# A change to a kernel

A Trainium2 kernel in raw Bass. Each change is traced through the code before it is run; then its result is given, and at the end why.

## The inputs

The reference program's inputs, by name, type and shape:

~~~text
L0_attn_x: float32 [4, 1024, 128]
L0_attn_Wq: float32 [128, 128]
L0_attn_Wk: float32 [128, 128]
L0_attn_Wv: float32 [128, 128]
L0_attn_Wo: float32 [128, 128]
L0_attn_W_down_kv: float32 [128, 32]
L0_attn_W_up_k: float32 [32, 128]
L0_attn_W_up_v: float32 [32, 128]
L0_ffn_w_router: float32 [128, 8]
L0_ffn_fc1_w: float32 [8, 128, 256]
L0_ffn_fc2_w: float32 [8, 128, 128]
L0_ffn_gate_w: float32 [128, 256]
L0_ffn_up_w: float32 [128, 256]
L0_ffn_down_w: float32 [256, 128]
~~~

## The kernel

This version passes the check below. Parts that the changes do not touch are left out, as marked.

~~~python
from contextlib import ExitStack
import numpy as np
import concourse.bass as bass
from concourse import mybir
F32 = mybir.dt.float32
BF16 = mybir.dt.bfloat16
I32 = mybir.dt.int32
U32 = mybir.dt.uint32
ALU = mybir.AluOpType
ACT = mybir.ActivationFunctionType
AX_X = mybir.AxisListType.X
P = 128
HEADS = 16
HD = 8
CLAMP = 10000.0
DECAY_RATE = 0.01 * 0.01
# ... lines 17 to 19 left out
NPART = 3
TERMS = NPART * NPART * HD
def shape_constants(S, D):
    pos = np.arange(S, dtype=np.float64) - S // 2
    rows = np.stack([np.exp(-DECAY_RATE * pos), np.exp(DECAY_RATE * pos)]).astype(np.float32)
    j, i = np.arange(P)[:, None].astype(np.float64), np.arange(P)[None, :].astype(np.float64)
    diag = np.exp(-2 * DECAY_RATE * np.maximum(j - i, 0.0))
    head_sum = np.zeros((P, 32))
    head_sum[np.arange(D), np.arange(D) // HD] = 1.0
    lane = np.tile(np.arange(8, dtype=np.float64), (P, 4))
    pack = np.concatenate([np.eye(P), diag, head_sum, lane, np.ones((P, 1))], axis=1).astype(np.float32)
    c = np.arange(2 * S - P, dtype=np.float64)[None, :]
    band = np.exp(-DECAY_RATE * np.abs(c - j - (S - P))).astype(np.float32)
    return rows, pack, band
def block_kernel(nc, x, Wq, Wk, Wv, Wo, Wd, Wuk, Wuv, Wr, fc1, fc2, gate_w, up_w, down_w,
                 decay_rows, const_pack, decay_band, out):
    B, S, D = x.shape
    L = Wd.shape[1]
    E, _, F2 = fc1.shape
    F = F2 // 2
    NT = S // P
    HALF = S // 2
    CT = HALF // P
    PAIRS = B * HEADS // 2
    PPB = HEADS // 2
    NCH = B * 2
    NE = E + gate_w.shape[1] // F
    SCALE = float(np.float32(1.0) / (np.sqrt(np.float32(D)) + np.float32(1e-8)))
    NORM_LIMIT = (SCORE_LIMIT / SCALE) ** 2
    assert D == P and HEADS * HD == P and F == P and S == 1024 and PPB == NT and NE == E + 2
# ... lines 50 to 52 left out
    parts_dram = nc.dram_tensor("parts_dram", (2, NPART, B * P, 2 * S), BF16, kind="Internal").ap()
    raw_dram = nc.dram_tensor("raw_dram", (2, B * P, S), F32, kind="Internal").ap()
    with ExitStack() as ctx:
        def sb(name, shape, dt=F32):
            return ctx.enter_context(nc.sbuf_tensor(name, shape, dt))
        def sem(name):
            return ctx.enter_context(nc.semaphore(name))
        xT = sb("xT", [P, B * S])
        attn_pair = xT[:, :].rearrange("t (p g c d) -> t p g c d", p=PAIRS, g=4, c=CT)
        attn_chunk = xT[:, :].rearrange("t (b x h c d) -> t b h c x d", b=B, x=HEADS, h=2, c=CT)
        qT = sb("qT", [P, B * S])
        kT = sb("kT", [P, B * S])
        qkT = (qT, kT)
        V_all = sb("V_all", [P, PAIRS, NT, 2 * HD])
        stacks = sb("stacks", [P, 3 * 2 * 2 * 2 * S], BF16)
        sv = stacks[:, :].rearrange("r (u k h v s) -> r u k h v s", u=3, k=2, h=2, v=2)
        probs = sb("probs", [P, 6, S])
        stage = sb("stage", [P, 2, NPART, 2 * S], BF16)
        ptmp = sb("ptmp", [P, 2, S])
        rows_sb = sb("rows_sb", [P, 2, S])
        cpk = sb("cpk", [P, const_pack.shape[1]])
        Vring = sb("Vring", [P, 3, NT, 2, 32])
        osb = sb("osb", [P, HALF])
        rec = sb("rec", [P, 16])
        Wq_sb = sb("Wq_sb", [P, D])
        Wkv_sb = sb("Wkv_sb", [P, 3, D])
# ... lines 79 to 85 stand in the diff
        test = sb("test", [P, 8])
        testv = sb("testv", [P, 3 * NCH])
        flag = sb("flag", [1, 1], I32)
        Wo_sb = sb("Wo_sb", [P, D])
        Wr_sb = sb("Wr_sb", [P, E])
        late = stage[:, :, :, :].rearrange("p k a s -> p (k a s)").bitcast(F32)
        up_sb = late[:, 0:NE * 2 * F].rearrange("p (e n) -> p e n", e=NE)
        dn_sb = late[:, NE * 2 * F:NE * (2 * F + D)].rearrange("p (e n) -> p e n", e=NE)
        small = sb("small", [P, 512])
        ident = cpk[:, 0:P]
        diag_fix = cpk[:, P:2 * P]
        head_sum = cpk[:, 2 * P:2 * P + 32]
        lane8 = cpk[:, 2 * P + 32:2 * P + 64]
        ones = cpk[:, 2 * P + 64:2 * P + 65]
        x_tok = probs[:, 0:B, :]
        gflat = stacks[:, :].bitcast(F32)
        g_qk = gflat[0:HD, 0:4 * S].rearrange("d (k h s) -> d k h s", k=2, h=2)
        g_band = gflat[:, 4 * S:4 * S + 2 * S - P]
        g_q = gflat[0:HD, 6 * S:6 * S + P]
        g_scores, g_probs, g_pT = probs[:, 0, :], probs[:, 1, :], probs[:, 2, :]
# ... lines 106 to 112 stand in the diff
        ps = ctx.enter_context(nc.psum_tensor("ps", [P, 8, HALF], F32))
        bank = [ps[:, n, :] for n in range(8)]
        slot = [ps[:, 2 * n:2 * n + 2, :].rearrange("p a b -> p (a b)") for n in range(3)]
        s_pack, s_rows, s_wkv, s_wq, s_late = (sem(n) for n in ("pack_loaded", "rows_loaded", "wkv_loaded", "wq_loaded", "late_loaded"))
        s_x = [sem(f"x_loaded{b}") for b in range(B)]
        wkv_added, fold_done, fold_copied = sem("wkv_added"), sem("fold_done"), sem("fold_copied")
        xT_ready, xT_copied = sem("xT_ready"), sem("xT_copied")
# ... lines 120 to 126 stand in the diff
        pool_stored = [sem("pool_stored_q"), sem("pool_stored_k")]
        pairs_stored = sem("pairs_stored")
        stack_loaded = [sem(f"stack_loaded{u}") for u in range(3)]
        scores_ready, diag_done = sem("scores_ready"), sem("diag_done")
        score_slots_free, prob_slots_free, exp_done = sem("score_slots_free"), sem("prob_slots_free"), sem("exp_done")
        v_copied, o_evacuated, o_turned, rec_done, o_kept = (sem(n) for n in ("v_copied", "o_evacuated", "o_turned", "rec_done", "o_kept"))
        g_raw, g_loaded, g_band_in, g_dve, g_pe, g_act = (sem(n) for n in ("g_raw", "g_loaded", "g_band_in", "g_dve", "g_pe", "g_act"))
        apart_ticks = sem("apart_ticks")
        attn_done = sem("attn_done")
        c_x = [sem("chunk_x0"), sem("chunk_x1")]
        c_a, c_aT, c_aTk, c_wo, c_y = (sem(n) for n in ("a_gathered", "a_turned", "a_kept", "wo_ready", "y_done"))
        c_lgk, pool_const, ln_chain, ln2_chain, route_chain = (sem(n) for n in ("logits_kept", "pool_const", "ln_chain", "ln2_chain", "route_chain"))
        c_var, c_rstd, c_xn, c_xnT, c_xnTk, c_lg = (sem(n) for n in ("var_done", "rstd_done", "xn_done", "xn_turned", "xn_kept", "logits_ready"))
        c_gap, c_exp, c_w = sem("gap_done"), sem("gap_exp"), sem("route_done")
        e_up, e_silu, e_hid, e_dn, e_part, e_acc = (sem(n) for n in ("up_ready", "silu_done", "hidden_done", "down_ready", "part_done", "acc_done"))
        c_shared, c_var2, c_rstd2, c_out = sem("shared_done"), sem("var2_done"), sem("rstd2_done"), sem("out_done")
        c_store = [sem("stored0"), sem("stored1")]
        block = ctx.enter_context(nc.Block())
        BODY_PAIRS = 3
        TPP = 2 * NT
        TPB = BODY_PAIRS * TPP
# ... lines 148 to 154 stand in the diff
            eng.sem_inc(apart_ticks, 1)
        class Chain:
            def __init__(self, eng, s, per_call):
                self.eng, self.s, self.per_call = eng, s, per_call
            def start(self, call, offset=0):
                self.base, self.k = call * self.per_call + offset, 0
            def link(self, ins, wait=True):
                self.k += 1
                ins.then_inc(self.s, 1)
                if wait:
                    self.eng.wait_ge(self.s, self.base + self.k)
# ... lines 166 to 181 left out
        def _(sp):
            sp.dma_start(cpk[:, :], const_pack).then_inc(s_pack, 16)
# ... lines 184 to 188 left out
            sp.dma_start(Wq_sb[:, :], Wq).then_inc(s_wq, 16)
            for b in range(B):
                sp.dma_start(x_tok[:, b, :].rearrange("p (t d) -> p t d", t=NT), x_tiles[b]).then_inc(s_x[b], 16)
            for v in range(2):
                sp.dma_start(rows_sb[:, v, :], decay_rows[v:v + 1, :].to_broadcast([P, S])).then_inc(s_rows, 16)
# ... lines 194 to 216 stand in the diff
                        apart(sp)
                        sp.wait_ge(pairs_stored, i * 3 + (u + 1))
                        load_pair(i * 3 + u, u)
                for p in range(TAIL, PAIRS):
# ... lines 221 to 227 stand in the diff
                    sp.dma_start(raw_dram[n].rearrange("(b r) s -> r b s", b=B),
                                 qkT[n][:, :].rearrange("r (b s) -> r b s", b=B)).then_inc(g_raw, 16)
                sp.wait_ge(g_raw, 32)
                with sp.Fori(0, PAIRS) as p:
                    sp.wait_ge(g_dve, p * (16 * G_LINKS) + 1)
                    for n in range(2):
                        sp.dma_start(g_qk[:, n, :, :],
                                     raw_dram[n, bass.ds(p * 2 * HD, 2 * HD), :].rearrange("(h d) s -> d h s", h=2)).then_inc(g_loaded, 16)
            sp.wait_ge(stage_stored, 32)
            sp.dma_start(up_sb[:, 0:E, :], fc1.rearrange("e h n -> h e n")).then_inc(s_late, 16)
            sp.dma_start(dn_sb[:, 0:E, :], fc2.rearrange("e i h -> i e h")).then_inc(s_late, 16)
# ... lines 239 to 245 stand in the diff
                sp.dma_start(x_res[q].rearrange("p (t d) -> p t d", t=CT),
                             x_rows[bass.ds(c * HALF, HALF), :].rearrange("(t p) d -> p t d", p=P)).then_inc(c_x[q], 16)
            def chunk_store(c, q):
                sp.wait_ge(c_out, c + 1)
                sp.dma_start(out_rows[bass.ds(c * HALF, HALF), :].rearrange("(t p) d -> p t d", p=P),
                             outb[q].rearrange("p (t d) -> p t d", t=CT)).then_inc(c_store[q], 16)
            for q in range(2):
                sp.sem_inc(c_store[q], 16)
            chunk_io(0, 0, True)
            chunk_io(1, 1, True)
            with sp.Fori(0, NCH // 2 - 1) as i:
                for q in range(2):
                    chunk_io(i * 2 + (q + 2), q, False)
                    chunk_store(i * 2 + q, q)
            for q in range(2):
                chunk_store(NCH - 2 + q, q)
            for q in range(2):
# ... lines 263 to 299 stand in the diff
            def gather(c, b, q):
                if b is not None:
                    pool.wait_ge(c_xnTk, c)
                nc.gpsimd.tensor_copy(a_chunk[q].rearrange("t (o c h d) -> t o c h d", o=1, c=CT, h=HEADS),
                                      attn_chunk[:, bass.ds(0 if b is None else b, 1), q, :, :, :]).then_inc(c_a, 1)
# ... lines 305 to 313 stand in the diff
                    pool.wait_ge(e_part, c * E + (e + 1))
                    if e:
                        pool.wait_ge(e_acc, c * E + e)
# ... lines 317 to 331 stand in the diff
                                            (wfold[:, 2, :], bank[4][:, 0:P]), (wfold[:, 3, :], bank[5][:, 0:P]))):
                act.wait_ge(fold_done, n + 1)
                nc.scalar.activation(dst, src, ACT.Copy).then_inc(fold_copied, 1)
            for b in range(B):
                for h in range(2):
                    act.wait_ge(xT_ready, 2 * b + h + 1)
                    nc.scalar.activation(xT[:, b * S + h * HALF:b * S + (h + 1) * HALF], bank[h], ACT.Copy).then_inc(xT_copied, 1)
                for h in range(2):
                    if b:
                        act.wait_ge(norm_ready, 2 * b + h - 1)
                    for n in range(2):
                        act.wait_ge(qk_ready, 4 * b + 2 * h + n + 1)
                        src = bank[2 + 2 * h + n]
                        nc.scalar.activation(qkT[n][:, b * S + h * HALF:b * S + (h + 1) * HALF], src, ACT.Copy)
                        k = n * NCH + 2 * b + h
                        nc.scalar.activation(sq[:, h, n, :], src, ACT.Square, accum_out=sums[:, k:k + 1]).then_inc(qk_kept, 1)
                for h in range(2):
# ... lines 349 to 351 left out
                    k = 2 * NCH + 2 * b + h
                    nc.scalar.activation(sqv.rearrange("p (w t e) -> p w t e", w=PPB, t=CT),
                                         V_all[:, b * PPB:(b + 1) * PPB, CT * h:CT * (h + 1), :], ACT.Square,
# ... lines 355 to 357 left out
            with act.If(fits >= P):
                with act.Fori(0, ROUNDS) as i:
                    for m in range(TPB):
# ... lines 361 to 363 left out
                        nc.scalar.activation(probs[:, m % 6, :], slot[m % 3], ACT.Exp, scale=SCALE).then_inc(score_slots_free, 1)
                for m in range(TAIL * TPP, TILES):
# ... lines 366 to 368 left out
                    nc.scalar.activation(probs[:, m % 6, :], slot[m % 3], ACT.Exp, scale=SCALE).then_inc(score_slots_free, 1)
            with act.Else():
                with act.Fori(0, PAIRS * 2 * NT) as n:
# ... lines 372 to 374 left out
            def keep_a(c, q):
                act.wait_ge(c_aT, c + 1)
                nc.scalar.activation(aT[q], bank[6], ACT.Copy).then_inc(c_aTk, 1)
            def keep_x(c, q):
                act.wait_ge(c_xnT, c + 1)
                nc.scalar.activation(xnT[q], bank[6], ACT.Copy).then_inc(c_xnTk, 1)
            def step(c, b, q, last):
                for e in range(NE):
                    act.wait_ge(e_up, c * NE + (e + 1))
                    nc.scalar.activation(silu[e % 2], bank[e % 2], ACT.Silu).then_inc(e_silu, 1)
                    if e == 2 and not last:
                        keep_a(c + 1, 1 - q)
                    if e == 7 and not last:
# ... lines 388 to 398 stand in the diff
            pe.wait_ge(s_pack, 16)
            pe.wait_ge(wkv_added, 1)
            nc.tensor.transpose(bank[2][:, 0:P], Wkv_sb[:, 2, :], ident).then_inc(fold_done, 1)
            pe.wait_ge(fold_copied, 1)
            mm(bank[3][0:L, 0:P], Wd_sb[:, :], wfold[:, 0, :], start=True, stop=True).then_inc(fold_done, 1)
            pe.wait_ge(fold_copied, 2)
            for n in range(2):
                mm(bank[4 + n][:, 0:P], wfold[0:L, 1, :], Wu_sb[:, n, :], start=True, stop=True).then_inc(fold_done, 1)
            pe.wait_ge(fold_copied, 4)
            pe.wait_ge(s_wq, 16)
            for b in range(B):
                pe.wait_ge(s_x[b], 16)
                if b:
                    pe.wait_ge(xT_copied, 2 * b)
                for h in range(2):
                    for t in range(CT):
                        last = nc.tensor.transpose(bank[h][:, t * P:(t + 1) * P],
                                                   x_tok[:, b, (h * CT + t) * P:(h * CT + t + 1) * P], ident)
                    last.then_inc(xT_ready, 1)
                for h in range(2):
                    pe.wait_ge(xT_copied, 2 * b + h + 1)
                    if b:
                        pe.wait_ge(qk_kept, 4 * (b - 1) + 2 * h + 2)
                    rhs = xT[:, b * S + h * HALF:b * S + (h + 1) * HALF]
                    mm(bank[2 + 2 * h], Wq_sb[:, :], rhs, start=True, stop=True).then_inc(qk_ready, 1)
                    mm(bank[3 + 2 * h], wfold[:, 2, :], rhs, start=True, stop=True).then_inc(qk_ready, 1)
                for h in range(2):
                    if b or h:
                        pe.wait_ge(v_kept, 2 * b + h)
                    for t in range(CT):
                        k = b * S + (h * CT + t) * P
# ... lines 430 to 439 stand in the diff
            pe.wait_ge(flag_ready, 1)
            fits = pe.value_load(flag[0:1, 0:1], min_val=0, max_val=P)
            with pe.If(fits >= P):
                def score_tile(i, m):
                    u, kt, h = (m // TPP) % BODY_PAIRS, (m % TPP) // 2, m % 2
                    if m % TPP == 0:
                        pe.wait_ge(stack_loaded[u], (i + m // TPB) * LOADS + LOADS)
                    pe.wait_ge(score_slots_free, i * TPB + (m + 1))
                    cuts = sorted({0, kt * P, HALF, S})
                    for lo, hi in zip(cuts, cuts[1:]):
                        v = 0 if lo >= kt * P else 1
                        last = mm(slot[m % 3][:, lo:hi], sv[:, u, 1, h, v, kt * P:(kt + 1) * P], sv[:, u, 0, h, v, lo:hi],
                                  start=True, stop=True)
                    last.then_inc(scores_ready, 1)
                def output_group(i, g):
                    u, kt = (g // NT) % BODY_PAIRS, g % NT
                    if kt == 0:
                        pe.wait_ge(v_copied, i * BODY_PAIRS + (g // NT + 1))
                        if g:
                            pe.wait_ge(o_evacuated, i * BODY_PAIRS + g // NT)
                    pe.wait_ge(score_slots_free, i * TPB + (2 * g + 2 + FREE0))
                    for h in range(2):
                        for qh in range(2):
                            r = 32 * (2 * h + qh)
                            last = mm(bank[6][r:r + 32, :], Vring[:, u, kt, h, :],
                                      probs[:, (2 * g + h) % 6, qh * HALF:(qh + 1) * HALF], start=(kt == 0), stop=(kt == NT - 1))
                    last.then_inc(prob_slots_free, 1)
                def turn_output(i, p):
                    pe.wait_ge(o_evacuated, i * BODY_PAIRS + (p + 1))
# ... lines 469 to 515 left out
            def project(c, q, first=False):
                pe.wait_ge(c_aTk, c + 1)
                if not first:
                    pe.wait_ge(c_lgk, c)
                for t in range(CT):
                    last = mm(bank[7][:, t * P:(t + 1) * P], aT[q][:, t * P:(t + 1) * P], Wo_sb[:, :], start=True, stop=True)
                last.then_inc(c_wo, 1)
# ... lines 523 to 533 left out
            def up(c, q, e):
                pe.wait_ge(e_hid, c * NE + (e + 1))
                if e == 0:
                    pe.wait_ge(c_xnTk, c + 1)
                mm(bank[e % 2], up_sb[:, e, 0:F], xnT[q], start=True, stop=True)
                mm(bank[2 + e % 2], up_sb[:, e, F:2 * F], xnT[q], start=True, stop=True).then_inc(e_up, 1)
            def down(c, e):
                pe.wait_ge(e_hid, c * NE + (e + 3))
                if e == 0:
                    pe.wait_ge(c_shared, c + 1)
                elif e >= 2:
                    pe.wait_ge(e_part, c * E + (e - 1))
                for t in range(CT):
                    last = mm(bank[4 + e % 2][:, t * P:(t + 1) * P], hid[e % 2][:, t * P:(t + 1) * P], dn_sb[:, e, :], start=True, stop=True)
                last.then_inc(e_dn, 1)
            def down_shared(c):
                pe.wait_ge(e_hid, c * NE + (NE + 2))
                pe.wait_ge(e_part, c * E + (E - 1))
                for t in range(CT):
                    mm(bank[4][:, t * P:(t + 1) * P], hid[0][:, t * P:(t + 1) * P], dn_sb[:, E, :], start=True, stop=False)
                    last = mm(bank[4][:, t * P:(t + 1) * P], hid[1][:, t * P:(t + 1) * P], dn_sb[:, E + 1, :], start=False, stop=True)
                last.then_inc(e_dn, 1)
            def step(c, b, q, last):
# ... lines 557 to 569 stand in the diff
                        if e == 6:
                            turn_x(c + 1, 1 - q)
                down_shared(c)
            turn_a(0, 0, first=True)
# ... lines 574 to 584 stand in the diff
            dve.wait_ge(s_wkv, 80)
            tt(Wkv_sb[:, 2, :], Wkv_sb[:, 0, :], Wkv_sb[:, 1, :], ALU.add).then_inc(wkv_added, 1)
            for u in range(3):
# ... lines 588 to 596 stand in the diff
                    nc.vector.tensor_copy(V_all[:, b * PPB:(b + 1) * PPB, CT * h:CT * (h + 1), :].rearrange("p w t e -> p t w e"),
# ... lines 598 to 627 stand in the diff
            link(ts(test[0:32, 0:1], testv[0:32, 2:3], NORM_LIMIT, None, ALU.is_le))
            dve.wait_ge(v_squared, 2 * B)
            dve.wait_ge(qk_kept, 4 * B)
            link(ts(testv[:, :], sums[:, :], SUM_LIMIT, None, ALU.is_le))
            link(nc.vector.tensor_reduce(test[:, 1:2], testv[:, :], AX_X, ALU.min))
            tt(test[:, 2:3], test[:, 0:1], test[:, 1:2], ALU.mult).then_inc(test_ready, 1)
# ... lines 634 to 637 left out
            with dve.If(fits >= P):
                def copy_v(i, p):
                    nc.vector.tensor_copy(Vring[:, p % 3, :, :, 0:HD],
                                          V_all[:, bass.ds(i * BODY_PAIRS + p, 1), :, :].rearrange("r o t (h d) -> r (o t) h d", h=2)).then_inc(v_copied, 1)
                def fix_diagonal(i, m):
                    kt = (m % TPP) // 2
                    dve.wait_ge(scores_ready, i * TPB + (m + 1))
                    d = slot[m % 3][:, kt * P:(kt + 1) * P]
                    tt(d, d, diag_fix, ALU.mult).then_inc(diag_done, 1)
                def evacuate(i, p):
                    dve.wait_ge(prob_slots_free, (i * BODY_PAIRS + (p + 1)) * NT + FREE0)
                    nc.vector.tensor_copy(osb[:, :], bank[6]).then_inc(o_evacuated, 1)
                def normalise(i, p):
                    dve.wait_ge(o_turned, i * BODY_PAIRS + (p + 1))
                    o = bank[7].rearrange("t (c g r) -> t g c r", c=CT, g=4)
                    rv = rec[:, :].rearrange("t (g c) -> t g c", g=4)
                    nc.vector.reciprocal(rv, o[:, :, :, HD]).then_inc(rec_done, 1)
                    dve.wait_ge(rec_done, i * BODY_PAIRS + (p + 1))
                    tt(attn_pair[:, bass.ds(i * BODY_PAIRS + p, 1), :, :, :].rearrange("t o g c d -> t (o g c) d"),
# ... lines 657 to 666 stand in the diff
                        copy_v(i, p + 1)
                dve.sem_inc(score_slots_free, FREE0)
                dve.sem_inc(prob_slots_free, FREE0)
                copy_v(0, 0)
                for m in range(7):
                    fix_diagonal(0, m)
# ... lines 673 to 677 left out
                evacuate(0, PAIRS - 1)
                normalise(0, PAIRS - 1)
                dve.wait_ge(o_kept, PAIRS)
                dve.sem_inc(attn_done, 1)
            with dve.Else():
                dve.wait_ge(g_band_in, 16)
                dve.sem_inc(g_dve, 1)
                chain = Chain(dve, g_dve, G_LINKS)
                with dve.Fori(0, PAIRS) as p:
                    dve.wait_ge(g_loaded, p * 32 + 32)
# ... lines 688 to 706 left out
                dve.sem_inc(attn_done, 1)
            ln = Chain(dve, ln_chain, 2)
            ln2 = Chain(dve, ln2_chain, 2)
# ... lines 710 to 723 left out
            def ln1_statistics(c, i, q):
# ... lines 725 to 727 left out
                tt(y_pre[q], bank[7], x_res[q], ALU.add).then_inc(c_y, 1)
                dve.wait_ge(c_y, c + 1)
                statistics(ln, y_pre[q], stats, mv, var, c_var)
            def ln1_rows(c, q):
                dve.wait_ge(c_rstd, c + 1)
                normal_rows(xn[q], y_pre[q], mv, rstd).then_inc(c_xn, 1)
            def route(c, q):
                rt.start(c)
                dve.wait_ge(c_lg, c + 1)
                nc.vector.tensor_copy(logits, bank[7][:, 0:CT * E].rearrange("t (c e) -> t c e", c=CT)).then_inc(c_lgk, 1)
# ... lines 738 to 741 left out
                rt.link(last)
                tt(gap, top8[:, :, 1], top8[:, :, 0], ALU.subtract).then_inc(c_gap, 1)
                for t in range(CT):
                    last = nc.vector.max_index(top_i[:, t, :], top8[:, t, :], logits[:, t, :])
                rt.link(last)
                rt.link(nc.vector.tensor_copy(idx_f, top_i))
                lanes = lane8.rearrange("t (c e) -> t c e", c=CT)
                tt(eq1, lanes, idx_f[:, :, 0:1].to_broadcast([P, CT, E]), ALU.is_equal)
                tt(eq2, lanes, idx_f[:, :, 1:2].to_broadcast([P, CT, E]), ALU.is_equal)
                dve.wait_ge(c_exp, c + 1)
                rt.link(ts(w2, gexp, 1.0, None, ALU.add))
                rt.link(nc.vector.reciprocal(w1, w2))
                rt.link(tt(w2, gexp, w1, ALU.mult))
                tt(eq1, eq1, w1.unsqueeze(2).to_broadcast([P, CT, E]), ALU.mult)
                rt.link(tt(eq2, eq2, w2.unsqueeze(2).to_broadcast([P, CT, E]), ALU.mult))
                rt.link(tt(weights[q], eq1, eq2, ALU.add))
                rt.end()
            def hidden(c, e):
                dve.wait_ge(e_silu, c * NE + (e + 1))
                tt(hid[e % 2], silu[e % 2], bank[2 + e % 2], ALU.mult).then_inc(e_hid, 1)
            def weigh(c, q, e):
                dve.wait_ge(e_dn, c * (E + 1) + (e + 1))
                if e >= 2:
# ... lines 765 to 774 stand in the diff
                    if not last:
                        if e == 3:
# ... lines 777 to 787 stand in the diff
                normal_rows(outb[q], outb[q], mv2, rstd2).then_inc(c_out, 1)
            dve.sem_inc(c_shared, 1)
# ... lines 790 to 800 stand in the diff
    import concourse.bacc as _bacc
    from concourse.bass_utils import run_bass_kernel_spmd as _run
    nc = _bacc.Bacc("TRN2", target_bir_lowering=False, num_devices=1)
    shape = inputs["L0_attn_x"].shape
    consts = dict(zip(("decay_rows", "const_pack", "decay_band"), shape_constants(shape[1], shape[2])))
    arrays, args = {}, []
    for name, a in [(n, inputs[n]) for n in _INS] + list(consts.items()):
        a = np.ascontiguousarray(a)
# ... lines 809 to 814 left out
~~~

## The check

Each version is built for the chip and then run in the instruction-level simulator with its race detector on. The run must end, and the outputs must be finite and agree with the reference within bounds. A version can fail by a data race, a semaphore race, a deadlock, NaN or inf, wrong values, a read of memory that it has not written, or a refusal by the build. The simulator fills memory that was never written with NaN and refuses most reads of bytes that still belong to an earlier tile. The race detector takes semaphore waits and drains, with what follows from them, as order. Queue order serves between TensorE's matmuls and transposes, except in the row-tile case below; on another engine it does not order a compute instruction's write after an earlier compute instruction's read, whatever the distance. It also counts as data races, when nothing orders them, two engines on one PSUM bank and 32-partition quadrant, reads included; two matmuls from different row tiles of one tiling mode into one bank and quadrant; and two Pool instructions in which different Q7 cores both read or both write the same 16 partitions, the cores being counted from each operand's start partition. A wait on an engine's compute instruction covers its earlier compute instructions. Most reads of SBUF or PSUM bytes last written under another tensor's name are refused, padding included.

## Change 1, to the kernel above

~~~diff
--- before.py
+++ after.py
@@ -79,7 +79,8 @@
         Wd_sb = sb("Wd_sb", [P, L])
         Wu_sb = sb("Wu_sb", [L, 2, D])
         wfold = sb("wfold", [P, 4, D])
-        sq = ptmp[:, :, :].rearrange("p a (k s) -> p a k s", k=2)
+        sq = sb("sq", [P, 2, 2, HALF], BF16)
+        head_sum_h = sb("head_sum_h", [P, 32], BF16)
         sqv = osb[:, :]
         sums = sb("sums", [P, 3 * NCH])
         nmax = sb("nmax", [64, NCH])
@@ -106,7 +107,9 @@
         g_stat = test[:, 4:8]
         NB = HALF
         ev = [gflat[:, n * NB:(n + 1) * NB] for n in range(22)]
-        x_res, a_chunk, y_pre, xn, xnT, outb = (ev[2 * n:2 * n + 2] for n in range(6))
+        x_res = [ptmp[:, 0, q * NB:(q + 1) * NB] for q in range(2)]
+        a_chunk = [ptmp[:, 1, q * NB:(q + 1) * NB] for q in range(2)]
+        y_pre, xn, xnT, outb = (ev[2 * n:2 * n + 2] for n in range(4))
         silu, hid, part_e = (ev[12 + 2 * n:14 + 2 * n] for n in range(3))
         aT = ev[18:20]
         acc = ev[20:22]
@@ -120,7 +123,8 @@
         qk_ready, qk_kept = sem("qk_ready"), sem("qk_kept")
         v_ready, v_kept, v_squared = sem("v_ready"), sem("v_kept"), sem("v_squared")
         norm_ready, norm_maxed = sem("norm_ready"), sem("norm_maxed")
-        prep_chain, stage_ready, stage_stored = sem("prep_chain"), sem("stage_ready"), sem("stage_stored")
+        prep_chain, stage_stored = sem("prep_chain"), sem("stage_stored")
+        stage_ready = [sem("stage_ready_q"), sem("stage_ready_k")]
         test_ready, test_summed, flag_ready = sem("test_ready"), sem("test_summed"), sem("flag_ready")
         pad_zeroed = sem("pad_zeroed")
         pool_chain = sem("pool_chain")
@@ -148,7 +152,7 @@
         ROUNDS = (PAIRS - 2) // BODY_PAIRS
         TAIL = ROUNDS * BODY_PAIRS
         FREE0 = 3
-        LOADS = 2 * 9 * 16
+        LOADS = 2 * NPART * 16
         TILES = PAIRS * TPP
         G_LINKS = 9
         def apart(eng):
@@ -194,23 +198,23 @@
             sp.dma_start(Wo_sb[:, :], Wo).then_inc(s_late, 16)
             sp.dma_start(Wr_sb[:, :], Wr).then_inc(s_late, 16)
             for n in range(2):
-                sp.wait_ge(stage_ready, n + 1)
+                sp.wait_ge(stage_ready[n], 1)
                 sp.dma_start(parts_dram[n, :, 0:P, :].rearrange("a r s -> r a s"), stage[:, n, :, :]).then_inc(stage_stored, 16)
             def load_pair(p, u):
                 for a in range(NPART):
-                    for b in range(NPART):
-                        r = (a * NPART + b) * HD
-                        for n, part in ((0, a), (1, b)):
-                            src = parts_dram[n, part, bass.ds(p * 2 * HD, 2 * HD), :].rearrange("(h d) s -> d h s", h=2)
-                            dst = sv[r:r + HD, u, n, :, :, :].rearrange("r h v s -> r h (v s)")
-                            sp.dma_start(dst, src).then_inc(stack_loaded[u], 16)
+                    rows = slice(a * NPART * HD, (a + 1) * NPART * HD)
+                    q_part = parts_dram[0, a, bass.ds(p * 2 * HD, 2 * HD), :].rearrange("(o h d) s -> o d h s", o=1, h=2)
+                    k_parts = parts_dram[1, :, bass.ds(p * 2 * HD, 2 * HD), :].rearrange("b (h d) s -> b d h s", h=2)
+                    for n, src in ((0, q_part.to_broadcast([NPART, HD, 2, 2 * S])), (1, k_parts)):
+                        dst = sv[rows, u, n, :, :, :].rearrange("(b d) h v s -> b d h (v s)", b=NPART)
+                        sp.dma_start(dst, src).then_inc(stack_loaded[u], 16)
+            sp.wait_ge(stage_stored, 32)
+            sp.wait_ge(pad_zeroed, 3)
+            for p in range(BODY_PAIRS):
+                load_pair(p, p)
             sp.wait_ge(flag_ready, 1)
             fits = sp.value_load(flag[0:1, 0:1], min_val=0, max_val=P)
             with sp.If(fits >= P):
-                sp.wait_ge(stage_stored, 32)
-                sp.wait_ge(pad_zeroed, 3)
-                for p in range(3):
-                    load_pair(p, p)
                 with sp.Fori(1, ROUNDS) as i:
                     for u in range(BODY_PAIRS):
                         sp.wait_ge(scores_ready, i * TPB + (u - 2) * TPP)
@@ -221,7 +225,10 @@
                     sp.wait_ge(scores_ready, (p - 2) * TPP)
                     sp.wait_ge(pairs_stored, p + 1)
                     load_pair(p, p % 3)
+                sp.wait_ge(pairs_stored, PAIRS)
             with sp.Else():
+                for u in range(BODY_PAIRS):
+                    sp.wait_ge(stack_loaded[u], LOADS)
                 sp.wait_ge(qk_kept, 4 * B)
                 sp.dma_start(g_band, decay_band).then_inc(g_band_in, 16)
                 for n in range(2):
@@ -239,7 +246,6 @@
             sp.dma_start(up_sb[:, E:NE, 0:F], gate_w.rearrange("h (j n) -> h j n", j=2)).then_inc(s_late, 16)
             sp.dma_start(up_sb[:, E:NE, F:2 * F], up_w.rearrange("h (j n) -> h j n", j=2)).then_inc(s_late, 16)
             sp.dma_start(dn_sb[:, E:NE, :], down_w.rearrange("(j i) h -> i j h", j=2)).then_inc(s_late, 16)
-            sp.wait_ge(attn_done, 1)
             def chunk_io(c, q, first):
                 if not first:
                     sp.wait_ge(c_y, c - 1)
@@ -263,37 +269,41 @@
                 sp.wait_ge(c_store[q], 16 * NCH // 2 + 16)
         @block.gpsimd
         def _(pool):
+            def split(src, n, v, k0):
+                tab = rows_sb[:, v ^ n, :]
+                hi, mid, lo = (stage[:, n, a, v * S:(v + 1) * S] for a in range(NPART))
+                f, r = ptmp[:, 0, :], ptmp[:, 1, :]
+                nc.gpsimd.tensor_tensor(f, src, tab, ALU.mult).then_inc(pool_chain, 1)
+                nc.gpsimd.tensor_tensor(hi, src, tab, ALU.mult).then_inc(pool_chain, 1)
+                pool.wait_ge(pool_chain, k0 + 2)
+                nc.gpsimd.tensor_tensor(r, f, hi, ALU.subtract).then_inc(pool_chain, 1)
+                nc.gpsimd.tensor_tensor(mid, f, hi, ALU.subtract).then_inc(pool_chain, 1)
+                pool.wait_ge(pool_chain, k0 + 4)
+                nc.gpsimd.tensor_tensor(lo, r, mid, ALU.subtract).then_inc(pool_chain, 1)
+                pool.wait_ge(pool_chain, k0 + 5)
+            pool.wait_ge(s_rows, 32)
+            pool.wait_ge(qk_kept, 4)
+            split(kT[:, 0:S], 1, 0, 0)
+            split(kT[:, 0:S], 1, 1, 5)
+            pool.sem_inc(stage_ready[1], 1)
             pool.wait_ge(flag_ready, 1)
             fits = pool.value_load(flag[0:1, 0:1], min_val=0, max_val=P)
             with pool.If(fits >= P):
                 pool.wait_ge(stage_stored, 32)
-                pool.wait_ge(s_rows, 32)
                 pool.sem_inc(pairs_stored, PPB)
                 with pool.Fori(1, B) as b:
                     for n in range(2):
                         for v in range(2):
-                            k0 = b * 20 + (n * 10 + v * 5 - 20)
-                            src = qkT[n][:, bass.ds(b * S, S)]
-                            tab = rows_sb[:, v ^ n, :]
-                            hi, mid, lo = (stage[:, n, a, v * S:(v + 1) * S] for a in range(NPART))
-                            f, r = ptmp[:, 0, :], ptmp[:, 1, :]
-                            nc.gpsimd.tensor_tensor(f, src, tab, ALU.mult).then_inc(pool_chain, 1)
-                            nc.gpsimd.tensor_tensor(hi, src, tab, ALU.mult).then_inc(pool_chain, 1)
-                            pool.wait_ge(pool_chain, k0 + 2)
-                            nc.gpsimd.tensor_tensor(r, f, hi, ALU.subtract).then_inc(pool_chain, 1)
-                            nc.gpsimd.tensor_tensor(mid, f, hi, ALU.subtract).then_inc(pool_chain, 1)
-                            pool.wait_ge(pool_chain, k0 + 4)
-                            nc.gpsimd.tensor_tensor(lo, r, mid, ALU.subtract).then_inc(pool_chain, 1)
-                            pool.wait_ge(pool_chain, k0 + 5)
+                            split(qkT[n][:, bass.ds(b * S, S)], n, v, b * 20 + (n * 10 + v * 5 - 10))
                             apart(pool)
                         pool.dma_start(parts_dram[n, :, bass.ds(b * P, P), :].rearrange("a r s -> r a s"),
                                        stage[:, n, :, :]).then_inc(pool_stored[n], 16)
                     for n in range(2):
                         pool.wait_ge(pool_stored[n], b * 16)
                     pool.sem_inc(pairs_stored, PPB)
+                pool.wait_ge(o_kept, PPB)
             with pool.Else():
-                pool.nop()
-            pool.wait_ge(attn_done, 1)
+                pool.wait_ge(attn_done, 1)
             nc.gpsimd.memset(mhalf, -0.5).then_inc(pool_const, 1)
             nc.gpsimd.memset(ebase, float(np.e)).then_inc(pool_const, 1)
             pool.wait_ge(pool_const, 2)
@@ -305,9 +315,11 @@
             def ln_power(c):
                 pool.wait_ge(c_var, c + 1)
                 nc.gpsimd.tensor_tensor(rstd, var, mhalf, ALU.pow).then_inc(c_rstd, 1)
-            def step(c, b, q, last):
+            def step(c, b, q, last, previous=True):
                 if not last:
                     gather(c + 1, b + q, 1 - q)
+                if previous:
+                    finish(c - 1)
                 pool.wait_ge(c_gap, c + 1)
                 nc.gpsimd.tensor_tensor(gexp, ebase, gap, ALU.pow).then_inc(c_exp, 1)
                 for e in range(E):
@@ -317,15 +329,17 @@
                     nc.gpsimd.tensor_tensor(acc[q], xn[q] if e == 0 else acc[q], part_e[e % 2], ALU.add).then_inc(e_acc, 1)
                     if e == 2 and not last:
                         ln_power(c + 1)
+            def finish(c):
                 pool.wait_ge(c_var2, c + 1)
                 nc.gpsimd.tensor_tensor(rstd2, var2, mhalf, ALU.pow).then_inc(c_rstd2, 1)
             gather(0, None, 0)
             ln_power(0)
+            step(0, 0, 0, False, previous=False)
             with pool.Fori(0, NCH // 2 - 1) as i:
-                for q in range(2):
-                    step(i * 2 + q, i, q, False)
-            for q in range(2):
-                step(NCH - 2 + q, NCH // 2 - 1, q, q == 1)
+                step(i * 2 + 1, i, 1, False)
+                step(i * 2 + 2, i + 1, 0, False)
+            step(NCH - 1, NCH // 2 - 1, 1, True)
+            finish(NCH - 1)
         @block.scalar
         def _(act):
             for n, (dst, src) in enumerate(((wfold[:, 0, :], bank[2][:, 0:P]), (wfold[0:L, 1, :], bank[3][0:L, 0:P]),
@@ -388,11 +402,11 @@
                         keep_x(c + 1, 1 - q)
             keep_a(0, 0)
             keep_x(0, 0)
+            step(0, 0, 0, False)
             with act.Fori(0, NCH // 2 - 1) as i:
-                for q in range(2):
-                    step(i * 2 + q, i, q, False)
-            for q in range(2):
-                step(NCH - 2 + q, NCH // 2 - 1, q, q == 1)
+                step(i * 2 + 1, i, 1, False)
+                step(i * 2 + 2, i + 1, 0, False)
+            step(NCH - 1, NCH // 2 - 1, 1, True)
         @block.tensor
         def _(pe):
             mm = nc.tensor.matmul
@@ -430,10 +444,9 @@
                         last = mm(bank[7][:, t * P:(t + 1) * P], xT[:, k:k + P], wfold[:, 3, :], start=True, stop=True)
                     last.then_inc(v_ready, 1)
                     pe.wait_ge(qk_kept, 4 * b + 2 * h + 2)
-                    if b or h:
-                        pe.wait_ge(norm_maxed, 2 * b + h)
+                    pe.wait_ge(norm_maxed, 2 * b + h + 1)
                     for n in range(2):
-                        last = mm(bank[6][32 * n:32 * n + 32, :], head_sum, sq[:, h, n, :], start=True, stop=True)
+                        last = mm(bank[6][32 * n:32 * n + 32, :], head_sum_h[:, :], sq[:, h, n, :], start=True, stop=True)
                     last.then_inc(norm_ready, 1)
             pe.wait_ge(test_ready, 1)
             mm(bank[0][0:1, 0:1], test[:, 2:3], ones, start=True, stop=True).then_inc(test_summed, 1)
@@ -557,13 +570,14 @@
                 up(c, q, 0)
                 for e in range(1, NE):
                     up(c, q, e)
-                    if not last:
-                        if e == 3:
-                            project(c + 1, 1 - q)
-                        if e == 9:
+                    if not last and e == 3:
+                        project(c + 1, 1 - q)
+                    if e < E:
+                        down(c, e - 1)
+                    if e == NE - 1:
+                        down(c, E - 1)
+                        if not last:
                             route(c + 1, 1 - q)
-                    if e < NE - 1:
-                        down(c, e - 1)
                     if not last:
                         if e == 1:
                             turn_a(c + 1, 1 - q)
@@ -574,11 +588,11 @@
             project(0, 0, first=True)
             turn_x(0, 0)
             route(0, 0)
+            step(0, 0, 0, False)
             with pe.Fori(0, NCH // 2 - 1) as i:
-                for q in range(2):
-                    step(i * 2 + q, i, q, False)
-            for q in range(2):
-                step(NCH - 2 + q, NCH // 2 - 1, q, q == 1)
+                step(i * 2 + 1, i, 1, False)
+                step(i * 2 + 2, i + 1, 0, False)
+            step(NCH - 1, NCH // 2 - 1, 1, True)
         @block.vector
         def _(dve):
             tt, ts = nc.vector.tensor_tensor, nc.vector.tensor_scalar
@@ -588,9 +602,15 @@
                 nc.vector.memzero(sv[64:P, u].rearrange("r k h v s -> r (k h v s)").bitcast(F32)).then_inc(pad_zeroed, 1)
             nc.vector.memset(Vring[:, :, :, :, :], 0.0).then_inc(prep_chain, 1)
             nc.vector.memset(test[:, 0:1], 1.0).then_inc(prep_chain, 1)
+            dve.wait_ge(s_pack, 16)
+            nc.vector.tensor_copy(head_sum_h[:, :], head_sum).then_inc(norm_maxed, 1)
             dve.wait_ge(prep_chain, 1)
             nc.vector.memset(Vring[:, :, :, :, HD:HD + 1], 1.0).then_inc(prep_chain, 1)
-            k = 3
+            links = [3]
+            def link(ins):
+                links[0] += 1
+                ins.then_inc(prep_chain, 1)
+                dve.wait_ge(prep_chain, links[0])
             for b in range(B):
                 for h in range(2):
                     dve.wait_ge(v_ready, 2 * b + h + 1)
@@ -598,30 +618,20 @@
                                           bank[7].rearrange("p (t w e) -> p t w e", t=CT, w=PPB)).then_inc(v_kept, 1)
                     dve.wait_ge(norm_ready, 2 * b + h + 1)
                     nc.vector.reduce_max(nmax[:, 2 * b + h:2 * b + h + 1], bank[6][0:64, :], AX_X).then_inc(norm_maxed, 1)
-                n, v = b // 2, b % 2
-                dve.wait_ge(qk_kept, 4)
-                dve.wait_ge(s_rows, 32)
-                hi, mid, lo = (stage[:, n, a, v * S:(v + 1) * S] for a in range(NPART))
-                f, r = probs[:, 4, :], probs[:, 5, :]
-                for ins in (lambda: tt(f, qkT[n][:, 0:S], rows_sb[:, v ^ n, :], ALU.mult),
-                            lambda: nc.vector.tensor_copy(hi, f),
-                            lambda: tt(r, f, hi, ALU.subtract),
-                            lambda: nc.vector.tensor_copy(mid, r)):
-                    ins().then_inc(prep_chain, 1)
-                    k += 1
-                    dve.wait_ge(prep_chain, k)
-                ins = tt(lo, r, mid, ALU.subtract)
-                ins.then_inc(prep_chain, 1)
-                k += 1
-                dve.wait_ge(prep_chain, k)
-                if v == 1:
-                    dve.sem_inc(stage_ready, 1)
-            def link(ins):
-                nonlocal_k[0] += 1
-                ins.then_inc(prep_chain, 1)
-                dve.wait_ge(prep_chain, nonlocal_k[0])
-            nonlocal_k = [k]
-            dve.wait_ge(norm_maxed, 2 * B)
+                if b < 2:
+                    v = b
+                    dve.wait_ge(qk_kept, 4)
+                    dve.wait_ge(s_rows, 32)
+                    hi, mid, lo = (stage[:, 0, a, v * S:(v + 1) * S] for a in range(NPART))
+                    f, r = probs[:, 4, :], probs[:, 5, :]
+                    link(tt(f, qT[:, 0:S], rows_sb[:, v, :], ALU.mult))
+                    link(nc.vector.tensor_copy(hi, f))
+                    link(tt(r, f, hi, ALU.subtract))
+                    link(nc.vector.tensor_copy(mid, r))
+                    link(tt(lo, r, mid, ALU.subtract))
+                    if v == 1:
+                        dve.sem_inc(stage_ready[0], 1)
+            dve.wait_ge(norm_maxed, 2 * B + 1)
             link(nc.vector.reduce_max(testv[0:64, 0:1], nmax[:, :], AX_X))
             link(nc.vector.tensor_copy(testv[0:32, 1:2], testv[32:64, 0:1]))
             link(tt(testv[0:32, 2:3], testv[0:32, 0:1], testv[0:32, 1:2], ALU.mult))
@@ -657,10 +667,10 @@
                        o[:, :, :, 0:HD].rearrange("t g c d -> t g c d"),
                        rv.unsqueeze(3).to_broadcast([P, 4, CT, HD]), ALU.mult).then_inc(o_kept, 1)
                 def tile_step(i, m, final=False):
-                    fix_diagonal(i, m)
                     r, p = m % TPP, m // TPP
                     if r == 3:
                         evacuate(i, p - 1)
+                    fix_diagonal(i, m)
                     if r == 6:
                         normalise(i, p - 1)
                     if r == 10 and not (final and p == PAIRS - 1):
@@ -765,10 +775,12 @@
                     dve.wait_ge(e_acc, c * E + (e - 1))
                 tt(part_e[e % 2].rearrange("t (c d) -> t c d", c=CT), bank[4 + e % 2].rearrange("t (c d) -> t c d", c=CT),
                    weights[q][:, :, e:e + 1].to_broadcast([P, CT, P]), ALU.mult).then_inc(e_part, 1)
-            def step(c, i, q, last):
+            def step(c, i, q, last, previous=True):
                 for e in range(NE):
                     hidden(c, e)
                     if e == 1:
+                        if previous:
+                            finish(c - 1, 1 - q)
                         route(c, q)
                     if 1 <= e <= E:
                         weigh(c, q, e - 1)
@@ -777,11 +789,12 @@
                             ln1_statistics(c + 1, i + q, 1 - q)
                         if e == 4:
                             ln1_rows(c + 1, 1 - q)
-                ln2.start(c)
                 dve.wait_ge(e_dn, c * (E + 1) + (E + 1))
                 dve.wait_ge(e_acc, c * E + E)
                 dve.wait_ge(c_store[q], i * 16 + 16)
                 tt(outb[q], bank[4], acc[q], ALU.add).then_inc(c_shared, 1)
+            def finish(c, q):
+                ln2.start(c)
                 dve.wait_ge(c_shared, c + 2)
                 statistics(ln2, outb[q], stats2, mv2, var2, c_var2)
                 dve.wait_ge(c_rstd2, c + 1)
@@ -790,11 +803,12 @@
             dve.sem_inc(e_hid, 2)
             ln1_statistics(0, 0, 0)
             ln1_rows(0, 0)
+            step(0, 0, 0, False, previous=False)
             with dve.Fori(0, NCH // 2 - 1) as i:
-                for q in range(2):
-                    step(i * 2 + q, i, q, False)
-            for q in range(2):
-                step(NCH - 2 + q, NCH // 2 - 1, q, q == 1)
+                step(i * 2 + 1, i, 1, False)
+                step(i * 2 + 2, i + 1, 0, False)
+            step(NCH - 1, NCH // 2 - 1, 1, True)
+            finish(NCH - 1, 1)
 _INS = ["L0_attn_x", "L0_attn_Wq", "L0_attn_Wk", "L0_attn_Wv", "L0_attn_Wo", "L0_attn_W_down_kv", "L0_attn_W_up_k",
         "L0_attn_W_up_v", "L0_ffn_w_router", "L0_ffn_fc1_w", "L0_ffn_fc2_w", "L0_ffn_gate_w", "L0_ffn_up_w", "L0_ffn_down_w"]
 def kernel(**inputs):
~~~

### Trace

1. The diff, hunk by hunk.
 - `sq` leaves `ptmp` for a BF16 tensor; `head_sum_h` is new.
 - `x_res` and `a_chunk` move from `stacks` to `ptmp`; `y_pre, xn, xnT, outb` become `ev[0:8]`.
 - `stage_ready` becomes two semaphores; `LOADS` becomes 96.
 - SP: six DMAs per pair; the first three pairs load before `flag_ready`; `pairs_stored, PAIRS` is added; the `attn_done` wait is removed.
 - Pool: `split` prepares k of batch 0; `k0` shifts; the If side ends with `o_kept, PPB` in place of `attn_done`; `finish` is deferred.
 - ACT, PE, DVE: step 0 is peeled.
 - PE: bf16 norm matmuls, `norm_maxed` plus one, `down(7)` and `route` moved.
 - DVE: head-sum cast, `link`, evacuate before the diagonal fix, deferred `finish`.

2. Norm path. The cast waits `s_pack, 16` and raises `norm_maxed` to 1. PE waits 2b+h+1: 1 at (0,0), 2 at (0,1) after one reduce, 2B for the last. DVE then waits 2B+1, which is one cast plus 2B reduces. Reuse of `sq[:, h]` waits `norm_ready, 2 * b + h - 1`, which is exactly the previous batch's matmul. Both operands are BF16 in SBUF and the output is fp32 PSUM. These counts agree.

3. Pool chain. A split adds 2+2+1 = 5, so the prologue ends at 10. In the loop b=1,n=0,v=0 gives 20-10 = 10, b=1,n=1,v=1 gives 25 and ends at 30, and b=2 starts at 30. Each split waits for its `lo`, so reuse of `ptmp` is ordered. `kT` batch 0 is covered by `qk_kept, 4`. `sq` no longer shares `ptmp` with these writes.

4. DVE chain. Three increments come before `links = [3]`; q of batch 0 adds five per v in b=0 and b=1. `stage_ready[0]` follows the wait on `lo`. SP waits for [0], then [1]; neither producer needs SP beyond the loads that it issues before these waits.

5. Pair loads. 3 parts × 2 sides × 16 = 96 = `LOADS`. The rows are 24a to 24a+23, 72 in all; rows 64 to 71 were zeroed first, under `pad_zeroed, 3`. Does the destination `b d h (v s)` step partitions in a second dim? The Trainium skill's DMA page warns that later dims stepping whole partitions mis-address. Here b steps 8 rows and d steps 1 row with count 8, so the two form one run of 24 partitions in order and can be one leading dim. Whether the builder merges them is not printed. This stays a risk, not a finding.

6. Early loads against the Else path. Else waits `stack_loaded[u], LOADS` for all u before `g_band` is loaded over the same bytes, so nothing overlaps there.

7. `x_res` in `ptmp`, with SP's `attn_done` wait gone. On the If side `pairs_stored` reaches PPB + (B-1)·PPB = PAIRS only after Pool's last split and store. On Else, `stage_stored, 32` follows `stage_ready[1]`, after Pool's prologue. The late loads over `stage` are covered by the same waits.

8. Expert loop on PE. e=1..7 run down(0..6), e=9 runs down(7). down(7) and up(9) both wait `e_hid` c·10+10, which is hidden(7) with the seed of 2. DVE does hidden(8), weigh(7), hidden(9); weigh(7) needs down(7), which needs nothing after hidden(7). There is no cycle. hid[1] is rewritten only after weigh(7).

9. Deferred `finish`. In step 1 DVE at e=1 waits `c_shared, 2`, met by the seed plus step 0, then `c_rstd2, 1`. Pool has passed gather(2), whose `c_xnTk, 2` came from step 0's e=7. In step 2 the write of outb[0] waits `c_store[0]` 32; store(0) is issued on `c_out, 1` from step 1. The final `finish(NCH - 1, 1)` has partners on both engines. SP issues io(3) after store(0) and before store(1), so x arrives in time. Peeling covers chunks 0, 1..NCH-2 and NCH-1.

10. Evacuate before the fix at r=3. It waits for group 8p-1, whose tiles end at 16p-1, already fixed. A cycle would need PE to issue that group only after score_tile(16p+6) or later. The PE interleave is left out; a six-slot probs ring suggests a shorter lag, but no printed line settles it.

11. Pool's early gather. `o_kept` at PPB means the eight pairs of batch 0 are written, so its read of `xT` is ordered. Its write goes to `ptmp` row 1, last used by Pool under chain waits. gather(1) waits `c_xnTk, 1`. What else did `attn_done` order? Before, DVE did `dve.wait_ge(o_kept, PAIRS)`, then `attn_done`, then Pool's gather, `c_a`, PE's turn, `c_aT`, ACT's keep, `c_aTk`, and `project(0, 0, first=True)`. That chain placed every DVE normalise before project.

12. Banks in that chain now. Bank 6: the last `turn_output` waits `o_evacuated` for the last pair, so turn_a is safe. ACT's aT write into `stacks` follows `c_aT`, behind all PE score reads. Bank 7: `normalise(0, PAIRS - 1)` reads `o = bank[7]` in the reciprocal and in the multiply. `project` writes bank[7] after only `c_aTk, 1`, since `first` skips `c_lgk`. With `c_a` available after eight pairs, PE can go from the last turn_output through turn_a and ACT's copy to project while DVE still reads bank 7.

13. Does a printed line close it? ACT has no `attn_done` wait before `keep_a(0, 0)`; PE goes from turn_a to project directly; SP's signals do not depend on DVE's last normalise. A PE wait on `o_kept, PAIRS` or `attn_done` could only stand in the left-out lines 469 to 515. The same bank and quadrants are written by TensorE and read by VectorE, which the Trainium skill's PSUM page calls a collision.

14. Weighing. Semaphore counts, chunk peeling and buffer moves hold. The partition-split DMA destination and the evacuate order are lesser risks. The strongest finding is that the order between DVE's last read of bank 7 and PE's first project went with Pool's `attn_done` wait, and no printed line restores it. The forecast is a data race on PSUM bank 7, with real doubt from the unseen PE lines.

Verdict before the run: it fails with a data race (chance of passing: 43 in 100).

### Result

The version was refused by the build.

~~~text
AssertionError: Cannot rearrange SBTensorHandle or PSumTensorHandle across different partitions
  line 826, in kernel: block_kernel(nc, *args, out)
  line 185, in block_kernel: @block.sync
  line 214, in _: load_pair(p, p)
  line 209, in load_pair: dst = sv[rows, u, n, :, :, :].rearrange("(b d) h v s -> b d h (v s)", b=NPART)
~~~

## Trying a fix

The trace left this as a risk in step 5. The assertion refuses line 209, `dst = sv[rows, u, n, :, :, :].rearrange("(b d) h v s -> b d h (v s)", b=NPART)`, reached from the early `load_pair(p, p)` on line 214. The slice has 24 partitions, and `(b d)` splits them into 3 by 8, which puts partitions into a second dimension. The change set this off by merging the three `b` blocks into one DMA per side. Each destination must keep its partitions in dimension 0 alone. The two sources cannot simply be merged into 24 rows: `b` has step 0 for q and jumps a whole part for k. A loop over `b` with blocks of `HD` rows supplies matching shapes. It issues 3 * 3 * 2 = 18 DMAs per pair, so `LOADS` must be 18 * 16 = 288. No other printed SBUF rearrange splits the partition dimension.

~~~diff
--- before.py
+++ after.py
@@ -153,5 +153,5 @@
         TAIL = ROUNDS * BODY_PAIRS
         FREE0 = 3
-        LOADS = 2 * NPART * 16
+        LOADS = 2 * NPART * NPART * 16
         TILES = PAIRS * TPP
         G_LINKS = 9
@@ -203,10 +203,10 @@
             def load_pair(p, u):
                 for a in range(NPART):
-                    rows = slice(a * NPART * HD, (a + 1) * NPART * HD)
-                    q_part = parts_dram[0, a, bass.ds(p * 2 * HD, 2 * HD), :].rearrange("(o h d) s -> o d h s", o=1, h=2)
-                    k_parts = parts_dram[1, :, bass.ds(p * 2 * HD, 2 * HD), :].rearrange("b (h d) s -> b d h s", h=2)
-                    for n, src in ((0, q_part.to_broadcast([NPART, HD, 2, 2 * S])), (1, k_parts)):
-                        dst = sv[rows, u, n, :, :, :].rearrange("(b d) h v s -> b d h (v s)", b=NPART)
-                        sp.dma_start(dst, src).then_inc(stack_loaded[u], 16)
+                    for b in range(NPART):
+                        r = (a * NPART + b) * HD
+                        for n, part in ((0, a), (1, b)):
+                            src = parts_dram[n, part, bass.ds(p * 2 * HD, 2 * HD), :].rearrange("(h d) s -> d h s", h=2)
+                            dst = sv[r:r + HD, u, n, :, :, :].rearrange("r h v s -> r h (v s)")
+                            sp.dma_start(dst, src).then_inc(stack_loaded[u], 16)
             sp.wait_ge(stage_stored, 32)
             sp.wait_ge(pad_zeroed, 3)
~~~

Each destination now keeps its 8 partitions in dimension 0, in the form that the passing kernel used, and 18 increments of 16 match `LOADS` on the If and the Else side. The early loads, the split of work and the deferred `finish` stay. The refusal hid every later fault. Steps 12 and 13 name the main one: `project(0, 0, first=True)` may write bank 7 while `normalise` reads it, unless a left-out PE wait orders them. That keeps the chance near even. Chance of passing: 50 in 100.

The patched version failed with a data race.

~~~text
PsumBankConflict: PSUM bank conflict (core 0): PE WRITE(ps) and the earlier DVE READ(ps) both use PSUM bank 7, partitions 0-31, and nothing orders them: the earlier instruction is DVE instruction #682 and engine PE is only synchronized with DVE instructions through #680. Two engines may not access one 2048-byte PSUM bank within the same 32-partition quadrant at the same time, reads included and whether or not their bytes overlap (here partitions 0-127 on DVE and 0-127 on PE): the bank is one single-ported RAM per partition and the hardware does not arbitrate. On trn2 the NEFF runs to completion and NRT reports TRAINIUM_NC_ERROR_TYPE_PSUM_COLLISION (NRT_EXEC_COMPLETED_WITH_ERR, code 1004), a colliding read can return corrupted data and a colliding Activation or DVE write is mostly dropped; measured for every pairing of a PE write, an Activation read or write and a DVE read or write in one block, clean across quadrants and across banks. Order the two with a semaphore wait, or put them on different banks. (neuron-cc's scheduler fences such pairs, in a pass concourse does not run; Tile s
~~~

### A second try, on top of the first

The first fault is gone: the build accepted the 8-row loads, and the bank 7 race that the refusal hid now shows. The message, cut at its end, puts a PE write against DVE instruction #682, a read, while PE is synchronized with DVE only through #680. Trace steps 12 and 13 describe this pair. `normalise(0, PAIRS - 1)` reads `bank[7]` in the reciprocal and the multiply. Pool's new wait `o_kept, PPB` lets `gather(0, None, 0)` raise `c_a` after eight pairs. PE then turns the chunk, ACT keeps it, and `project(0, 0, first=True)` waits only for `c_aTk, 1` before writing `bank[7]`. The old Pool wait on `attn_done` had ordered this. Restoring it there would undo the early gather. A PE wait on `attn_done` in the first `project` supplies the order, since DVE raises it after `o_kept, PAIRS`, and the Else side raises it too.

~~~diff
--- before.py
+++ after.py
@@ -529,5 +529,7 @@
             def project(c, q, first=False):
                 pe.wait_ge(c_aTk, c + 1)
-                if not first:
+                if first:
+                    pe.wait_ge(attn_done, 1)
+                else:
                     pe.wait_ge(c_lgk, c)
                 for t in range(CT):
~~~

The wait places all DVE reads of the attention output in bank 7 before the first projection. DVE's path to `attn_done` needs PE's last `turn_output`, which PE issues before `turn_a(0, 0, first=True)`, so no cycle forms. The semaphore reaches 1 once on either side, and the wait consumes nothing. Later projections still wait for `c_lgk`. What remains open is another fault behind this one, in the deferred `finish` or in the buffers moved to `ptmp`; the counts traced there hold. Chance of passing: 78 in 100.

The patched version passed the check.

The last run confirms that the wait on `attn_done` closes the bank 7 race, and that 8-row loads with `LOADS` at 288 satisfy the counts; the patched version was not run on a chip. The wait cures the race. It takes away only the overlap of the first `project` with the last `normalise`, and that overlap was the fault itself. The first patch gives up the batched pair loads, with 18 DMAs again in place of six, while the early loads and the early gather stay.

## Why change 1 failed

The deciding rule is the builder's: an SBUF or PSUM handle may not be rearranged across partitions, wherever the resulting addresses would fall. The Trainium skill's DMA page gives the related rule that the partition comes from dim 0 alone, but says such a view "builds and runs" and mis-addresses. This builder refuses it earlier. The passing kernel's `rearrange("r h v s -> r h (v s)")` left r whole.

For the second fault the rule is that two engines on one PSUM bank and quadrant need a wait between them. Pool's `attn_done` wait before its first gather had supplied that order indirectly.

On a chip. The build refuses this version, so no program exists and nothing reaches a chip.

The trace in hindsight. Step 5 reached the line and left it open. It argued that the two dims "can be one leading dim", and closed with "This stays a risk, not a finding". That weighed the resulting addresses, while the string itself splits axis 0 of an SBUF tensor. The dim-0 rule, and the removed form that kept r whole, marked this as the operand to rule on first. Step 14 then ranked it below the bank 7 race.

Steps 12 and 13, which hold, found that race, and the run after the first try reported it. The verdict of a data race named a fault that was there, but the build refusal came first.

To carry over. When several small DMAs are merged into one, check that every SBUF-side rearrange leaves the partition axis whole, and do the splitting on the DRAM side or with separate DMAs, as the patch does. A doubt whether the build accepts an operand ranks ahead of a race, because the build meets it first.
